# A change to a kernel

A Trainium2 kernel in raw Bass. Each change is traced through the code before it is run; then its result is given, and at the end why.

## The inputs

From the reference program:

~~~python
kernel_name = 'mk_cond_resid_d2_seqx_r2_c85c95'
~~~

The reference program's inputs, by name, type and shape:

~~~text
x: float32 [8, 512, 512]
cond_1024: float32 [8, 512]
L0_cond_base_layer: float32 [512, 512]
L0_cond_w1: float32 [512, 512]
L0_cond_b1: float32 [512]
L0_cond_w2: float32 [512, 8192]
L0_cond_b2: float32 [8192]
L0_cond_ln_g: float32 [512]
L0_cond_ln_b: float32 [512]
L1_cond_router_W: float32 [1024, 8]
L1_cond_router_bias: float32 [8]
L1_cond_w1: float32 [512, 1024]
L1_cond_w3: float32 [512, 1024]
L1_cond_w2: float32 [1024, 512]
L1_cond_W1e: float32 [8, 512, 512]
L1_cond_W2e: float32 [8, 512, 512]
~~~

## The kernel

This version passes the check below. Parts that the changes do not touch are left out, as marked.

~~~python
from contextlib import ExitStack
import concourse.bass as bass
from concourse import mybir
ALU = mybir.AluOpType
ACT = mybir.ActivationFunctionType
F32 = mybir.dt.float32
F32R = mybir.dt.float32r
I32 = mybir.dt.int32
U32 = mybir.dt.uint32
AX = mybir.AxisListType.X
ds = bass.ds
P = 128
TOPK = 2
LN_EPS = 1e-5
GATE_EPS = 1e-9
CH = 512
ROW, EROW, LAST = range(3)
COLS = 3
def build(nc, x, cond, base, cw1, cb1, cw2, cb2, ln_g, ln_b, rw, rb, w1, w3, w2, w1e, w2e, out):
    NB, T, D = x.shape
    KC = D // P
    TT = T // P
    HS = w1.shape[1]
    HC = HS // P
    E, _, HE = w1e.shape
    RK = cw2.shape[1] // (2 * D)
    N = NB * T
    NT = N // P
    GR = TT * P
# ... lines 30 to 32 left out
    PIECES = (2 * KC * HS + HC * D) // PIECE
    GROUPS_MAX = (N * TOPK + E * (GR - 1)) // GR
    SURE = N * TOPK // GR
    TAB = -(-(GROUPS_MAX + 1) // 8) * 8
    assert NB == 8 and T == D == HE == CH and TT == KC == 4 and E == 8 and HS == 1024 and RK == 8
    EARLY = 2
# ... lines 39 to 41 left out
    LOW, SCORES, STACK = 32, 64, 96
    KS = 72
    GB = 2
    GT = GB * TT
# ... lines 46 to 54 stand in the diff
    ys_d = nc.dram_tensor("ys_d", (GROUPS_MAX * GR, D), F32, kind="Internal").ap()
    x_view = x.rearrange("b (t p) d -> p (b t) d", p=P)
    x1_view = x1_d.rearrange("(n p) d -> p n d", p=P)
    out_view = out.rearrange("b (t p) d -> p (b t) d", p=P)
# ... lines 59 to 64 left out
    def row_bc(v, parts):
        return v.rearrange("(a n) -> a n", a=1).broadcast_to([parts, v.shape[0]])
    with ExitStack() as ctx:
        def sb(name, shape, dt=F32, where=ctx):
            return where.enter_context(nc.sbuf_tensor(name, shape, dt))
        def sem(name):
            return ctx.enter_context(nc.semaphore(name))
        M = [ctx.enter_context(nc.psum_tensor(f"M{i}", [P, CH], F32)) for i in range(4)]
        K = [ctx.enter_context(nc.psum_tensor(f"K{i}", [P, CH], F32)) for i in range(2)]
        L = ctx.enter_context(nc.psum_tensor("L", [P, CH], F32))
        Rb = ctx.enter_context(nc.psum_tensor("Rb", [P, CH], F32))
        U = K
        V = [L, Rb]
        G = K + V
# ... lines 79 to 82 left out
        WP, TP, SP_, XWP = M[2], M[3], L, Rb
        with ExitStack() as st:
            w2c = sb("w2c", [P, RING, KC, CC], F32, st)
            with ExitStack() as z:
# ... lines 87 to 94 left out
            XTB = sb("XTB", [P, KC, RK, 2, NB], F32, st)
        with ExitStack() as st:
# ... lines 97 to 99 left out
        with ExitStack() as st:
            sb("piece_hold", [P, KC * QC], F32, st)
            stkb = sb("stkb", [KS, D], F32R, st)
        with ExitStack() as st:
# ... lines 104 to 109 stand in the diff
            bh = sb("bh", [P, KC, D], F32R, st)
            bl = sb("bl", [P, KC, D], F32R, st)
            xtok = sb("xtok", [P, TT, D], F32, st)
            x1tok5 = sb("x1tok5", [P, TT, D], F32, st)
        w2h = sb("w2h", [P, HC, D], F32R)
        w2l = sb("w2l", [P, HC, D], F32R)
# ... lines 116 to 123 left out
        pos_all = sb("pos_all", [P, NT * TOPK])
        pos_int = sb("pos_int", [P, NT * TOPK], I32)
        ypos = sb("ypos", [P, NT * TOPK], I32)
        gate_all = sb("gate_all", [P, NT * TOPK])
# ... lines 128 to 136 left out
        with ExitStack() as st:
# ... lines 138 to 143 left out
            msk = sb("msk", [P, GT, TOPK, E], F32, st)
            tk = sb("tk", [P, GT, TOPK, E], F32, st)
            sg = sb("sg", [P, GT * TOPK], F32, st)
            mkE = sb("mkE", [P, E, GT + 2], F32, st)
            pre = sb("pre", [P, E, GT + 2], F32, st)
            keep = sb("keep", [P, E, GT + 2], F32, st)
            at = sb("at", [P, E, GT + 1], F32, st)
        tw = sb("tw", [P, 12, E])
        twi = sb("twi", [P, 4, E], I32)
# ... lines 153 to 159 stand in the diff
        x1h = sb("x1h", [P, KC, T], F32R)
        x1l = sb("x1l", [P, KC, T], F32R)
        with ExitStack() as st:
            with ExitStack() as z:
                XW = sb("XW", [P, D], F32, z)
# ... lines 165 to 167 left out
            with ExitStack() as z:
# ... lines 169 to 172 left out
        with ExitStack() as st:
            hg = sb("hg", [P, 2, T], F32, st)
            yo = sb("yo", [P, TT, D], F32, st)
        slf = sb("slf", [P, 2, T])
        gTh = sb("gTh", [P, 2, T], F32R)
        gTl = sb("gTl", [P, 2, T], F32R)
# ... lines 179 to 207 left out
        with ExitStack() as st:
# ... lines 209 to 216 left out
            hTl = sb("hTl", [P, KC, GR], F32R, st)
            e2raw = sb("e2raw", [P, KC, D], F32, st)
        with ExitStack() as st:
            xres = sb("xres", [P, TT, D], F32, st)
# ... lines 221 to 228 stand in the diff
        w2c_in = [sem(f"w2c_in{i}") for i in range(RING)]
        wraw_in = [sem(f"wraw_in{i}") for i in range(2)]
        base_in = [sem(f"base_in{k}") for k in range(KC)]
        consts = sem("consts")
        waited = {e.engine: sem(f"waited_{n}") for n, e in
                  (("sp", nc.sync), ("pool", nc.gpsimd), ("dve", nc.vector), ("act", nc.scalar), ("pe", nc.tensor))}
# ... lines 235 to 250 left out
        xw_out = sem("xw_out")
# ... lines 252 to 258 left out
        sb_in = [sem(f"sb_in{i}") for i in range(2)]
# ... lines 260 to 294 left out
        pad_out = sem("pad_out")
        tabs = sem("tabs")
        dt_ = sem("dt")
        dy = sem("dy")
# ... lines 299 to 306 stand in the diff
                self.g_lo = sem(f"g_lo_{tag}")
# ... lines 308 to 313 stand in the diff
        xr_in = sem("xr_in")
        xt_f = sem("xt_f")
        xg_hi = sem("xg_hi")
        xg_lo = sem("xg_lo")
# ... lines 318 to 322 left out
        e2_lo = sem("e2_lo")
# ... lines 324 to 328 left out
        y_sb = sem("y_sb")
        y_out = [sem(f"y_out{i}") for i in range(2)]
        xq_in = sem("xq_in")
        xq_turned = sem("xq_turned")
        xres_in = sem("xres_in")
        xf_hi = sem("xf_hi")
        xf_lo = sem("xf_lo")
        pos_f = sem("pos_f")
        y_in = sem("y_in")
        gate_f = sem("gate_f")
        acc = sem("acc")
        comb = sem("comb")
# ... lines 341 to 357 left out
        K_USES = [("x", 0, 0), ("x", 0, 1), ("x", 0, 3)] + [("x", b, t) for b in range(1, NB) for t in range(TT)]
# ... lines 359 to 363 left out
        def k_free(eng, kind, b, t):
            n = K_AT[kind, b, t] - 2
            if n >= 0:
                was, wb, wt = K_USES[n]
# ... lines 368 to 379 left out
        def value(eng, col, at_, hi, lo=0):
            alone(eng)
            return eng.value_load(tab_i[0:1, ds(at_ * COLS + col, 1)], min_val=lo, max_val=hi)
        H_FREE, Y_FREE, YO_FREE = 2, KC, 16
        def groups(eng, body):
            last = value(eng, LAST, 0, GROUPS_MAX - 1, 1)
# ... lines 386 to 389 left out
        def alone(eng):
            eng.sem_inc(waited[eng.engine], 1)
        def acc_before(m):
            return m * (2 * TT) if isinstance(m, int) and m <= 1 else m * (2 * TT) - TT
        def first(b):
            return isinstance(b, int) and b == 0
# ... lines 396 to 408 left out
        def ffn_act(act, ffn, b, none, after={}, amid={}):
            for h in range(HC):
                n = b * HC + h
                act.wait_ge(ffn.u_ps, n + 1)
                if h >= 2 or not none:
                    act.wait_ge(ffn.g_lo, n - 1)
                nc.scalar.activation(slf[:, h % 2], U[h % 2][:], ACT.Silu).then_inc(ffn.silu, 1)
                if h in amid:
                    amid[h]()
                act.wait_ge(ffn.g_f, n + 1)
                before(act, ffn, b, h, none)
                nc.scalar.copy(gTh[:, h % 2], slf[:, h % 2]).then_inc(ffn.g_hi, 1)
                if h in after:
                    after[h]()
        def ffn_dve(dve, ffn, b, after={}, amid={}):
            for h in range(HC):
                n = b * HC + h
                dve.wait_ge(ffn.silu, n + 1)
                dve.wait_ge(ffn.v_ps, n + 1)
                nc.vector.tensor_tensor(slf[:, h % 2], V[h % 2][:], slf[:, h % 2], ALU.mult).then_inc(ffn.g_f, 1)
                if h in amid:
                    amid[h]()
                dve.wait_ge(ffn.g_hi, n + 1)
                nc.vector.tensor_tensor(gTl[:, h % 2], slf[:, h % 2], gTh[:, h % 2].bitcast(F32),
                                        ALU.subtract).then_inc(ffn.g_lo, 1)
                if h in after:
                    after[h]()
        def load_piece(sp, n):
# ... lines 437 to 439 left out
            if n % 3 < 2:
                src = (w1, w3)[n % 3].rearrange("(k p) c -> p k c", p=P)[:, :, n // 3 * QC:(n // 3 + 1) * QC]
# ... lines 442 to 446 left out
        def ranks(g):
            if g == NG - 1:
                return M[TT - 1][:, 0:(GT + 1) * E]
            at_ = 2 * GT * E + (g % 2) * (GT + 1) * E
            return Rb[:, at_:at_ + (GT + 1) * E]
# ... lines 452 to 457 stand in the diff
                sp.dma_start(dst, src).then_inc(small_in, 16)
            for t in range(TT):
                sp.dma_start(xtok[:, t], x_view[:, t, :]).then_inc(x_in[t], 16)
# ... lines 461 to 469 left out
            def load_x(b, t):
                home, landed, _ = x_home(b)
# ... lines 472 to 558 left out
            def load_rows(g):
                row = value(sp, ROW, g, E * REGION - GR)
                rows = xs_d[ds(row, GR), :].rearrange("(n t) (j f) -> j t n f", t=32, j=4)
# ... lines 562 to 587 left out
            last = value(sp, LAST, 0, GROUPS_MAX - 1, SURE - 1)
# ... lines 589 to 605 left out
            def load_quarters(b):
                alone(sp)
                rows = quarters(b + F0)
                for j in range(4):
                    sp.dma_start(xq[32 * j:32 * j + 32].rearrange("p t i f -> p (t i) f"), rows[j]).then_inc(xq_in, 16)
            load_quarters(0)
            store_y(last, 0)
            store_y(last, 1)
            sp.wait_ge(acc, TT)
            sp.wait_ge(x1_out[HELD], 32)
            sp.dma_start(xres[:], x1_view[:, HELD * TT:(HELD + 1) * TT, :]).then_inc(xres_in, 16)
            sp.wait_ge(xq_turned, TT)
            load_quarters(1)
            sp.wait_ge(comb, TT)
            sp.dma_start(out_view[:, KEPT * TT:(KEPT + 1) * TT, :], total[:]).then_inc(out_st, 16)
            sp.wait_ge(acc, acc_before(1) + TT)
            sp.dma_start(xres[:], x1_view[:, F0 * TT:(F0 + 1) * TT, :]).then_inc(xres_in, 16)
            sp.wait_ge(comb, 2 * TT)
            sp.dma_start(out_view[:, HELD * TT:(HELD + 1) * TT, :], total[:]).then_inc(out_st, 16)
            def fblock(b, ends):
                sp.wait_ge(acc, acc_before(b + 1) + TT)
# ... lines 627 to 633 stand in the diff
                sp.dma_start(out_view[:, ds(b * TT + (F0 - 1) * TT, TT), :], total[:]).then_inc(out_st, 16)
                for t in range(TT if ends else 0):
                    sp.wait_ge(comb, (b + 2) * TT + t + 1)
                    sp.dma_start(out_view[:, (b + F0) * TT + t:(b + F0) * TT + t + 1, :], total[:, t:t + 1]).then_inc(out_st, 16)
            with sp.Fori(1, NF - 1) as b:
                fblock(b, False)
            fblock(NF - 1, True)
            sp.wait_ge(out_st, 16 * (NB - 1 + TT))
        @block.gpsimd
        def _(pool):
            nc.gpsimd.memset(ident[:], 0.0).then_inc(consts, 1)
            nc.gpsimd.memset(ones[:], 1.0).then_inc(consts, 1)
            pool.wait_ge(consts, 2)
            nc.gpsimd.affine_select(out=ident[:], in_=ident[:], compare_op=ALU.not_equal, fill=1.0, base=0,
                                    pattern=[[-1, P]], channel_multiplier=1).then_inc(consts, 1)
            pool.wait_ge(base_lo, KC)
            nc.gpsimd.affine_select(out=upper[:], in_=ones[:], compare_op=ALU.is_gt, fill=0.0, base=0,
                                    pattern=[[1, P]], channel_multiplier=-1).then_inc(consts, 1)
            nc.gpsimd.iota(iota8[:], pattern=[[1, E]], base=0, channel_multiplier=0,
                           allow_small_or_imprecise_dtypes=True).then_inc(consts, 1)
# ... lines 654 to 673 left out
            def load_factors(home, blocks, landed):
                alone(pool)
                for rows, src in (((0, RK), xwh_rows), ((RK, 2 * RK), xwh_rows), ((2 * RK, 3 * RK), xwl_rows),
                                  ((LOW, LOW + RK), xwh_rows)):
                    pool.dma_start(home[rows[0]:rows[1]], src[1][:, blocks]).then_inc(landed, 16)
            pool.wait_ge(xw_hi, 1)
            alone(pool)
            pool.dma_start(xwh_d, XWh[:]).then_inc(xw_out, 16)
            pool.wait_ge(xw_lo, 1)
            alone(pool)
            pool.dma_start(xwl_d, XWl[:]).then_inc(xw_out, 16)
            pool.wait_ge(consts, 17)
            pool.wait_ge(xw_out, 32)
            load_factors(SB, slice(0, EARLY), sb_in[0])
            load_factors(SBx, slice(EARLY, NB), sb_in[1])
            for b in range(NB):
                pool.wait_ge(pos_rdy, b // GB + 1)
                x1_ready(pool, b)
                alone(pool)
                for t in range(TT):
                    for k in range(TOPK):
                        c = (b * TT + t) * TOPK + k
# ... lines 696 to 701 stand in the diff
            pool.wait_ge(ys_zero, 16 * (GROUPS_MAX - SURE))
            for s in range(2):
                pool.wait_ge(y_out[s], last * 16 + (16 + YO_FREE))
            pool.wait_ge(y_ps, last * TT + (TT + Y_FREE))
            alone(pool)
            def gather(b, m):
                nc.gpsimd.tensor_copy(pos_fix[:], ypos[:, ds(b * (TT * TOPK), TT * TOPK)]).then_inc(pos_f, 1)
                pool.wait_ge(pos_f, m + 1)
                if not (isinstance(m, int) and m == 0):
                    pool.wait_ge(comb, m * TT)
                alone(pool)
                for c in range(TT * TOPK):
# ... lines 714 to 716 left out
                    ).then_inc(y_in, 16)
                pool.wait_ge(y_in, (m + 1) * (16 * TT * TOPK))
            gather(KEPT, 0)
# ... lines 720 to 723 left out
        def _(act):
# ... lines 725 to 821 left out
            def cut_e1(g, m):
# ... lines 823 to 826 left out
                nc.scalar.copy(e1h[:, :, cols], e1raw[:, :, cols]).then_inc(e1_hi, 1)
            def cut_e2(g, m):
                act.wait_ge(e2_in, g * 16 + 16)
                act.wait_ge(y_ps, g * TT + Y_FREE)
                nc.scalar.copy(e2h[:, m], e2raw[:, m]).then_inc(e2_hi, 1)
            def cut_x(g, t):
                act.wait_ge(xt_f, g * TT + t + 1)
                if first(g):
                    act.wait_ge(S.v_ps, 2 * HC)
                else:
                    act.wait_ge(h_ps, g * KC)
                nc.scalar.copy(x1h[:, :, t * P:(t + 1) * P], xt[:, t % 2]).then_inc(xg_hi, 1)
            def gelu(g, m):
                act.wait_ge(h_ps, g * KC + m + 1)
                act.wait_ge(ht_lo, g * KC + (m - 1 + H_FREE))
                nc.scalar.activation(hg[:, m % 2], G[m][:], ACT.Gelu).then_inc(h_g, 1)
                act.wait_ge(h_g, g * KC + m + 1)
                act.wait_ge(y_ps, g * TT + Y_FREE)
                nc.scalar.copy(hTh[:, m], hg[:, m % 2]).then_inc(ht_hi, 1)
            def keep_y(g, t):
# ... lines 847 to 855 stand in the diff
            first_rows = {HC - 1: lambda: (cut_x(0, 0), cut_x(0, 1))}
            first_e1 = {2: lambda: (cut_e1(0, 0), cut_e1(0, 1)), 3: lambda: (cut_e1(0, 2), cut_e1(0, 3))}
            ffn_act(act, S, 1, False, first_e1, first_rows)
            act.sem_inc(y_sb, Y_FREE)
            cut_x(0, 2)
            cut_x(0, 3)
            act.wait_ge(S.g_lo, 2 * HC)
            nc.scalar.activation(gelu_on[:], iotap[:], ACT.Gelu).then_inc(a0, 1)
            def pass_group(g, n):
# ... lines 865 to 876 left out
                gelu(g, 3)
                if n is not None:
                    cut_e1(n, 3)
# ... lines 880 to 903 stand in the diff
                n[0] += 1
                ins.then_inc(dt_, 1)
                dve.wait_ge(dt_, n[0])
            tt, ts, red = nc.vector.tensor_tensor, nc.vector.tensor_scalar, nc.vector.tensor_reduce
            cnt, nt, ends, past, rows, t9 = (tw[:, i] for i in (0, 1, 2, 3, 4, 9))
            col = [tab[:, i:i + 1] for i in range(COLS)]
            tmp = [tw[:, 10, i:i + 1] for i in range(2)]
            link(nc.vector.scalar_tensor_tensor(out=cnt, in0=iota8[:], scalar=-float(REGION), in1=taken[:],
                                                op0=ALU.mult, op1=ALU.add))
            link(ts(twi[:, 0], cnt, float(GR - 1), None, ALU.add))
            link(ts(twi[:, 0], twi[:, 0], 9, None, ALU.logical_shift_right))
            link(nc.vector.tensor_copy(nt, twi[:, 0]))
            link(nc.vector.tensor_tensor_scan(ends, ones[:, 0:E], nt, 0.0, ALU.mult, ALU.add))
            link(ts(past, ends, iotap[:, 0:1], None, ALU.is_le))
            link(red(tmp[1], past, AX, ALU.add))
            link(ts(col[EROW], tmp[1], float(E - 1), float(KC), ALU.min, ALU.mult))
            link(ts(rows, nt, -float(GR), float(REGION), ALU.mult, ALU.add))
# ... lines 921 to 928 left out
        def rows_in_ys(dve):
            n = [0]
            def link(ins):
                n[0] += 1
                ins.then_inc(dy, 1)
                dve.wait_ge(dy, n[0])
            tt, ts = nc.vector.tensor_tensor, nc.vector.tensor_scalar
# ... lines 936 to 942 left out
        def gate_weights(dve):
            n = [0]
            def link(ins):
                n[0] += 1
                ins.then_inc(gates, 1)
                dve.wait_ge(gates, n[0])
            tt, ts = nc.vector.tensor_tensor, nc.vector.tensor_scalar
# ... lines 950 to 962 left out
        def _(dve):
            tt, ts = nc.vector.tensor_tensor, nc.vector.tensor_scalar
            n0 = [0]
            def link(ins):
                n0[0] += 1
                ins.then_inc(d0, 1)
                dve.wait_ge(d0, n0[0])
# ... lines 970 to 984 left out
            def st_lo(b):
                dve.wait_ge(s_hi, b + 1)
                rows = slice(LOW, LOW + RK)
# ... lines 988 to 1228 left out
            for t in range(TT):
                dve.wait_ge(S.sum_ps, t + 1)
                for j in range(4):
                    own = x1tok[i][:, t].rearrange("p (j c f) -> p j c f", j=4, c=KC)[:, j]
                    ins = nc.vector.scalar_tensor_tensor(
# ... lines 1234 to 1269 left out
            last = groups(dve, pass_group)
            def prepare(b, m):
                nc.vector.tensor_copy(gate_fix[:], gate_all[:, ds(b * (TT * TOPK), TT * TOPK)]).then_inc(gate_f, 1)
                dve.wait_ge(gate_f, m + 1)
                dve.wait_ge(xres_in, m * 16 + 16)
                if not first(m):
                    dve.wait_ge(out_st, m * 16)
            def fused(t, part, scale, n, done_):
                if n is not None:
                    dve.wait_ge(acc, n)
                    ins = nc.vector.scalar_tensor_tensor(out=total[:, t], in0=part, scalar=scale, in1=total[:, t],
                                                         op0=ALU.mult, op1=ALU.add)
                else:
                    for j in range(4):
                        ins = nc.vector.scalar_tensor_tensor(
# ... lines 1285 to 1287 left out
                            op0=ALU.mult, op1=ALU.add)
                ins.then_inc(done_, 1)
            def add_shared(t, of, n, done_):
                if isinstance(of, int) and of == 0:
                    dve.wait_ge(S.sum_ps, TT + t + 1)
                else:
                    dve.wait_ge(F.sum_ps, of * TT - 2 * TT + (t + 1))
                fused(t, M[t][:], 1.0 / 3, n, done_)
# ... lines 1296 to 1339 stand in the diff
        def _(pe):
            mm = nc.tensor.matmul
            def mm3(o, ah, al, bh_, bl_, start, stop):
                mm(o, ah, bh_, start=start, stop=False)
                mm(o, ah, bl_, start=False, stop=False)
                return mm(o, al, bh_, start=False, stop=stop)
            def turn8(dst, at_, src, k):
                return nc.tensor.transpose(dst[:, at_ + k * 8:at_ + (k + 1) * 8], src[:, k * P:(k + 1) * P], ident[0:8, 0:8])
            def xtr_part(b, t, c):
# ... lines 1349 to 1353 left out
                bank = k_bank("x", b, t)
                last_mm = nc.tensor.transpose(bank[:, c * P:(c + 1) * P], home[:, t, c * P:(c + 1) * P], ident[:])
                if c == KC - 1:
                    last_mm.then_inc(xt_ps, 1)
# ... lines 1358 to 1360 left out
            def base_half(b, t, half, between=lambda n: None):
# ... lines 1362 to 1374 left out
                rows = slice(t * P, (t + 1) * P)
                for i in range(2):
# ... lines 1377 to 1381 left out
                    last_mm = mm(bank[:], xh[:, c, rows], bl[:, c], start=False, stop=(c == KC - 1 and b < EARLY))
# ... lines 1383 to 1385 left out
            def pair(t, c, between=lambda n: None):
                xh, xl = xT[0]
                rows = slice(t * P, (t + 1) * P)
# ... lines 1389 to 1396 left out
                last_mm = mm(M[t][:], xh[:, c, rows], bl[:, c], start=False, stop=(c == KC - 1))
# ... lines 1398 to 1412 left out
            def scores(b):
# ... lines 1414 to 1420 left out
                for k in range(KC):
                    mm(s_bank(b)[0:STACK, :], SA[:, k, b], xh[:, k], start=(k == 0), stop=False)
                    last_mm = mm(s_bank(b)[0:STACK, :], SA[:, k, b], xl[:, k], start=False, stop=(k == KC - 1))
# ... lines 1424 to 1571 left out
            def ffn(S, b, xh, xl, banks, x_ready, sum_free, w13_ready=lambda h, i: None, w2_ready=lambda h: None, ups_first=False,
                    before_sums=lambda: None):
                def sums(h):
                    pe.wait_ge(S.g_lo, b * HC + h + 1)
                    w2_ready(h)
                    for t in range(TT):
                        if h == 0:
                            sum_free(t)
                        rows = slice(t * P, (t + 1) * P)
                        s_ = h % 2
                        last_mm = mm3(M[t][:], gTh[:, s_, rows], gTl[:, s_, rows], w2h[:, h], w2l[:, h], h == 0, h == HC - 1)
                        if h == HC - 1:
                            last_mm.then_inc(S.sum_ps, 1)
                    if h < HC - 1:
                        last_mm.then_inc(S.o_ps, 1)
                for h in range(HC):
                    n = b * HC + h
                    if h >= 2 or banks is None:
                        pe.wait_ge(S.silu, n - 1)
                        pe.wait_ge(S.g_f, n - 1)
                    part, cols = h * P // QC, slice(h * P % QC, h * P % QC + P)
                    for i, (bank, s_) in enumerate(((U[h % 2], S.u_ps), (V[h % 2], S.v_ps))):
                        w13_ready(h, i)
                        if h < 2 and banks is not None:
                            banks(h, i)
                        for k in range(KC):
                            if h == 0 and i == 0:
                                x_ready(k)
                            last_mm = mm3(bank[:], w13h[:, i, part, k, cols], w13l[:, i, part, k, cols], xh[:, k], xl[:, k],
                                          k == 0, k == KC - 1)
                        last_mm.then_inc(s_, 1)
                    if ups_first and h == HC - 2:
                        continue
                    if ups_first and h == HC - 1:
                        sums(HC - 3)
                    if h == 1:
                        before_sums()
                    if h > 0:
                        sums(h - 1)
                sums(HC - 1)
# ... lines 1612 to 1627 left out
            def mm1(g):
                pe.wait_ge(xg_lo, g * TT + TT)
                for m in range(KC):
# ... lines 1631 to 1633 left out
                    for k in range(KC):
                        last_mm = mm3(G[m][:], e1h[:, k, cols], e1l[:, k, cols], x1h[:, k], x1l[:, k], k == 0, k == KC - 1)
                    last_mm.then_inc(h_ps, 1)
            def mm2(g):
                for m in range(KC):
                    pe.wait_ge(ht_lo, g * KC + (m + 1 + H_FREE))
                    pe.wait_ge(e2_lo, g * KC + m + 1)
                    for t in range(TT):
                        if m == 0:
                            pe.wait_ge(h_g, g * KC + t + 1)
                        rows = slice(t * P, (t + 1) * P)
                        last_mm = mm3(G[t][:], hTh[:, m, rows], hTl[:, m, rows], e2h[:, m], e2l[:, m], m == 0, m == KC - 1)
                        if m == KC - 1:
                            last_mm.then_inc(y_ps, 1)
            pe.sem_inc(y_ps, Y_FREE)
            pe.wait_ge(tab_in, 16)
            pe.wait_ge(S.silu, 2 * HC)
            pe.wait_ge(S.g_f, 2 * HC)
            def pass_group(g, n):
# ... lines 1653 to 1667 stand in the diff
_OUTS = [((8, 512, 512), 'float32')]
def kernel(**inputs):
    import numpy as _np
    import concourse.bacc as _bacc
# ... lines 1672 to 1675 left out
    for name in _INS:
        a = _np.ascontiguousarray(inputs[name])
        arrays[f"in_{name}_dram"] = a
        args.append(nc.dram_tensor(f"in_{name}_dram", a.shape, _mybir.dt.from_np(a.dtype), kind="ExternalInput").ap())
    for i, (shape, dtype) in enumerate(_OUTS):
        dt = _mybir.dt.from_np(_np.dtype(dtype))
        args.append(nc.dram_tensor(f"out_{i}_dram", shape, dt, kind="ExternalOutput").ap())
# ... lines 1683 to 1686 left out
~~~

## The check

Each version is built for the chip and then run in the instruction-level simulator with its race detector on. The run must end, and the outputs must be finite and agree with the reference within bounds. A version can fail by a data race, a semaphore race, a deadlock, NaN or inf, wrong values, a read of memory that it has not written, or a refusal by the build. The simulator fills memory that was never written with NaN and refuses most reads of bytes that still belong to an earlier tile.

## Change 1, to the kernel above

~~~diff
--- before.py
+++ after.py
@@ -46,9 +46,15 @@
     NG = NB // GB
     NF = NB - 2
     HELD, KEPT = 0, 1
+    NP = 7
+    HT = T // 2
+    UP1_A, SUM_2, DIF_3, SUM_1, UP1_B, UP3_B, DIF_4, UP3_A = range(8)
+    STREAMED = (1, 2, 3, 5, 6, 7)
+    SPLIT = float(2 ** 12 + 1)
     F0 = 2
     xwh_d = nc.dram_tensor("xwh_d", (P, D), F32R, kind="Internal").ap()
     xwl_d = nc.dram_tensor("xwl_d", (P, D), F32R, kind="Internal").ap()
+    wide_d = nc.dram_tensor("wide_d", (len(STREAMED), P, 2 * NP * 2 * P), F32, kind="Internal").ap()
     x1_d = nc.dram_tensor("x1_d", (N, D), F32, kind="Internal").ap()
     xs_d = nc.dram_tensor("xs_d", (E * REGION, D), F32, kind="Internal").ap()
     tab_d = nc.dram_tensor("tab_d", (TAB, COLS), I32, kind="Internal").ap()
@@ -104,6 +110,15 @@
             sb("ring_hold", [P, 2 * KC * CC + KC * QC], F32, st)
             SBx = sb("SBx", [KS, NB - EARLY, D], F32R, st)
         xtok_b = w2c[:, 0, 2:4, :].rearrange("p k (u d) -> p (k u) d", u=2)
+        with ExitStack() as st:
+            wide = [sb(f"wide{i}", [P, 2, NP, 2, P], F32R, st) for i in range(4)]
+            parts = sb("parts", [P, 8, 2, P], F32, st)
+        with ExitStack() as st:
+            cuts = [sb(f"cuts{i}", [P, 2, NP, 2, P], F32, st) for i in range(4)]
+        with ExitStack() as st:
+            sb("wide_hold", [P, 4 * 2 * NP * 2 * P], F32, st)
+            xsum = sb("xsum", [P, 2, 2, HT], F32, st)
+            vv = sb("vv", [P, 2, T], F32, st)
         w13h = sb("w13h", [P, 2, HS // QC, KC, QC], F32R)
         w13l = sb("w13l", [P, 2, HS // QC, KC, QC], F32R)
         with ExitStack() as st:
@@ -153,7 +168,8 @@
         step = sb("step", [P, NT * TOPK])
         slots = sb("slots", [P, NT * TOPK])
         tab_i = sb("tab_i", [1, TAB * COLS], I32)
-        sb("route_hold", [P, 704])
+        xdif = sb("xdif", [P, 2, HT])
+        sb("route_hold", [P, 704 - 2 * HT])
         with ExitStack() as st:
             SA = sb("SA", [P, KC, NB, STACK], F32R, st)
             SB = sb("SB", [KS, 2, D], F32R, st)
@@ -221,8 +237,28 @@
             total = sb("total", [P, TT, D], F32, st)
             x1raw = sb("x1raw", [P, KC, TT, P], F32, st)
             xq = sb("xq", [P, TT, 4, P], F32, st)
-            sb("sum_hold", [P, 5, CH * 2], F32, st)
+            xmh, xml = [sb("xmh0", [P, 2, HT], F32R, st)], [sb("xml0", [P, 2, HT], F32R, st)]
+            wide.append(sb("wide4", [P, 2, NP, 2, P], F32R, st))
+            m1s = sb("m1s", [P, HT], F32, st)
+            sb("sum_hold", [P, HT], F32, st)
             yb = sb("yb", [P, TT * TOPK, D], F32, st)
+            for i in (1, 2):
+                xmh.append(sb(f"xmh{i}", [P, 2, HT], F32R, st))
+                xml.append(sb(f"xml{i}", [P, 2, HT], F32R, st))
+        def halves(v, c):
+            return v[:, c].rearrange("p (k n) -> p k n", k=2)
+        def raw(k, n):
+            return x1raw[:, 2 * k:2 * k + 2, 2 * n:2 * n + 2].rearrange("p k t n -> p k (t n)")
+        XM = [(halves(x1h, 0), halves(x1l, 0), raw(0, 0), 4), (halves(x1h, 1), halves(x1l, 1), xsum[:, 1], 6),
+              (xmh[0][:], xml[0][:], raw(0, 1), 7), (halves(x1h, 2), halves(x1l, 2), xsum[:, 0], 5),
+              (halves(x1h, 3), halves(x1l, 3), raw(1, 0), 4), (xmh[1][:], xml[1][:], xdif[:], 8),
+              (xmh[2][:], xml[2][:], raw(1, 1), 4)]
+        MADE, MIXES = 8, 7
+        def place(h, i):
+            n = (NP * h + i) % 8
+            return G[n % TT][:, n // TT * HT:n // TT * HT + HT]
+        def home_of(h):
+            return {0: 0, 4: 1, 1: 2, 5: 2, 2: 3, 6: 3, 3: 4, 7: 4}[h]
         small_in = sem("small_in")
         net_in = sem("net_in")
         late_in = sem("late_in")
@@ -299,8 +335,9 @@
         ys_zero = sem("ys_zero")
         class Ffn:
             def __init__(self, tag):
-                self.u_ps = sem(f"u_ps_{tag}")
-                self.v_ps = sem(f"v_ps_{tag}")
+                if tag == "s":
+                    self.u_ps = sem(f"u_ps_{tag}")
+                    self.v_ps = sem(f"v_ps_{tag}")
                 self.silu = sem(f"silu_{tag}")
                 self.g_f = sem(f"g_f_{tag}")
                 self.g_hi = sem(f"g_hi_{tag}")
@@ -308,6 +345,12 @@
                 self.o_ps = sem(f"o_ps_{tag}")
                 self.sum_ps = sem(f"sum_ps_{tag}")
         S, F = Ffn("s"), Ffn("f")
+        prod_ps = sem("prod_ps")
+        m1_sb = sem("m1_sb")
+        mixed = sem("mixed")
+        wide_in = [sem(f"wide_in{i}") for i in range(3)]
+        raw_in, RAW_0 = sb_in[1], 64
+        wide_out, WIDE_0 = xw_out, 32
         gates = sem("gates")
         tab_out = sem("tab_out")
         tab_in = sem("tab_in")
@@ -452,6 +495,7 @@
         CHOSEN_IN, RANK_IN = (2, 3, 5), (3, 4, 6)
         PIECE_AT = {(6, 1): 0, (7, 4): 1}
         PIECE_AFTER = {0: (3, 4), 1: (5, 6), 2: (7, 8), 3: (9,), 4: (10,), 5: (11,)}
+        WIDE_DONE = 17 + 8 * HC
         @block.sync
         def _(sp):
             for dst, src in ((craw[:], cond), (lng[:], row_bc(ln_g, 8)), (lnb[:], row_bc(ln_b, 8))):
@@ -627,7 +671,7 @@
                 alone(sp)
                 sp.dma_start(xres[:], x1_view[:, ds(b * TT + F0 * TT, TT), :]).then_inc(xres_in, 16)
                 if not ends:
-                    sp.wait_ge(xq_turned, b * TT + TT)
+                    sp.wait_ge(xq_turned, b * MADE + TT)
                     load_quarters(b + 1)
                 sp.wait_ge(comb, (b + 2) * TT)
                 alone(sp)
@@ -696,6 +740,38 @@
                         pool.indirect_dma_start(
                             out=xs_d, out_offset=bass.IndirectOffsetOnAxis(ap=pos_int[:, c:c + 1].bitcast(U32), axis=0),
                             in_=x1tok[b][:, t, :], in_offset=None).then_inc(scat[b], 16)
+            n_p = [17]
+            def link(ins):
+                n_p[0] += 1
+                ins.then_inc(consts, 1)
+                pool.wait_ge(consts, n_p[0])
+            pool.wait_ge(raw_in, RAW_0)
+            pool.wait_ge(S.v_ps, 2 * HC)
+            stored = {}
+            for i, h in enumerate((3, 5, 6, 7, 1, 2, 0, 4)):
+                alone(pool)
+                for at_, w, k in ((UP1_A, w1, 0), (UP1_B, w1, 1), (UP3_A, w3, 0), (UP3_B, w3, 1)):
+                    pool.dma_start(parts[:, at_], w.rearrange("(k p) c -> p k c", p=P)[:, 2 * k:2 * k + 2, h * P:(h + 1) * P]
+                                   ).then_inc(raw_in, 16)
+                pool.wait_ge(raw_in, RAW_0 + 64 * (i + 1))
+                for to, a, b, op in ((SUM_1, UP3_A, UP3_B, ALU.add), (SUM_2, SUM_1, UP1_A, ALU.subtract),
+                                     (DIF_3, UP1_A, UP3_A, ALU.subtract), (DIF_4, UP1_B, SUM_2, ALU.subtract)):
+                    link(nc.gpsimd.tensor_tensor(parts[:, to], parts[:, a], parts[:, b], op))
+                slot = {0: 0, 4: 1}.get(h, 2 + i % 2)
+                if slot in stored:
+                    pool.wait_ge(wide_out, WIDE_0 + 16 * stored[slot])
+                hi, lo, all_ = wide[slot][:, 0], wide[slot][:, 1], parts[:, 0:NP]
+                big, less = cuts[slot][:, 0], cuts[slot][:, 1]
+                link(nc.gpsimd.tensor_scalar(big, all_, SPLIT, None, ALU.mult))
+                link(nc.gpsimd.tensor_tensor(less, big, all_, ALU.subtract))
+                link(nc.gpsimd.tensor_tensor(hi, big, less, ALU.subtract))
+                link(nc.gpsimd.tensor_tensor(lo, all_, hi.bitcast(F32), ALU.subtract))
+                if h in STREAMED:
+                    alone(pool)
+                    pool.dma_start(wide_d[STREAMED.index(h)], wide[slot][:].rearrange("p a i k c -> p (a i k c)").bitcast(F32)
+                                   ).then_inc(wide_out, 16)
+                    stored[slot] = len(stored) + 1 if slot not in stored else max(stored.values()) + 1
+            assert n_p[0] == WIDE_DONE
             pool.wait_ge(tab_in, 16)
             last = value(pool, LAST, 0, GROUPS_MAX - 1, 1)
             pool.wait_ge(tabs, 3)
@@ -847,9 +923,12 @@
                 act.wait_ge(y_ps, g * TT + (t + 1 + Y_FREE))
                 act.wait_ge(y_out[t // 2], g * 16 + YO_FREE)
                 nc.scalar.copy(yo[:, t], G[t][:]).then_inc(y_sb, 1)
-            def cut_x1(b):
-                for c in range(KC):
-                    nc.scalar.copy(x1h[:, c], x1raw[:, c].rearrange("p t n -> p (t n)")).then_inc(xf_hi, 1)
+            def cut_x1(b, i, free=True):
+                hi, _, of, made = XM[i]
+                act.wait_ge(xq_turned, b * MADE + made)
+                if free:
+                    act.wait_ge(prod_ps, b * (NP * HC) + (i + 1 - NP))
+                nc.scalar.copy(hi, of).then_inc(xf_hi, 1)
             after = {h: lambda h=h: [cut_piece(n) for n in PIECE_AFTER[h]] for h in PIECE_AFTER}
             after[6] = cut_kept
             ffn_act(act, S, 0, True, after)
@@ -880,24 +959,57 @@
                     for t in range(TT):
                         cut_x(n, t)
                 else:
-                    act.wait_ge(xq_turned, TT)
                     act.wait_ge(h_ps, g * KC + KC)
-                    cut_x1(0)
+                    act.wait_ge(e2_lo, g * KC + KC)
+                    for i in range(NP):
+                        cut_x1(0, i, False)
                 for t in range(TT):
                     keep_y(g, t)
             last = groups(act, pass_group)
-            def fblock(b):
-                if first(b):
-                    for s in range(2):
-                        act.wait_ge(y_out[s], last * 16 + (16 + YO_FREE))
-                else:
-                    act.wait_ge(xq_turned, b * TT + TT)
-                    act.wait_ge(F.v_ps, b * HC)
-                    cut_x1(b)
-                ffn_act(act, F, b, first(b))
-            fblock(0)
-            with act.Fori(1, NF) as b:
-                fblock(b)
+            def load_wide(h):
+                alone(act)
+                act.dma_start(wide[home_of(h)][:].rearrange("p a i k c -> p (a i k c)").bitcast(F32), wide_d[STREAMED.index(h)]
+                              ).then_inc(wide_in[home_of(h) - 2], 16)
+            for s_ in range(2):
+                act.wait_ge(y_out[s_], last * 16 + (16 + YO_FREE))
+            act.wait_ge(wide_out, WIDE_0 + 16 * len(STREAMED))
+            load_wide(3)
+            def end_gate(b, h):
+                act.wait_ge(mixed, b * (MIXES * HC) + (MIXES * h + MIXES))
+                nc.scalar.activation(slf[:, h % 2], slf[:, h % 2], ACT.Silu).then_inc(F.silu, 1)
+            def split_gate(b, h):
+                act.wait_ge(F.g_f, b * HC + (h + 1))
+                if h >= 2:
+                    act.wait_ge(F.o_ps, b * (HC - 1) + (h - 1))
+                elif not first(b):
+                    act.wait_ge(*((F.o_ps, b * (HC - 1)) if h == 0 else (F.sum_ps, b * TT)))
+                nc.scalar.copy(gTh[:, h % 2], slf[:, h % 2]).then_inc(F.g_hi, 1)
+            def fblock(b, ends):
+                for h in range(HC):
+                    none = first(b) and h == 0
+                    was = (b, h - 1) if h > 0 else (b - 1, HC - 1)
+                    if not none:
+                        end_gate(*was)
+                        if was[1] in (1, 2, 3):
+                            load_wide(was[1] + 4)
+                        if was[1] in (5, 6, 7) and not (ends and h > 0):
+                            load_wide(was[1] - 4)
+                    act.wait_ge(prod_ps, b * (NP * HC) + (NP * h + 1))
+                    nc.scalar.copy(m1s[:], place(h, 0)).then_inc(m1_sb, 1)
+                    if not none:
+                        split_gate(*was)
+                    if h == 0 and not first(b):
+                        for i in (5, 6):
+                            cut_x1(b, i)
+                    if h == HC - 1 and not ends:
+                        for i in range(5):
+                            cut_x1(b + 1, i)
+            fblock(0, False)
+            with act.Fori(1, NF - 1) as b:
+                fblock(b, False)
+            fblock(NF - 1, True)
+            end_gate(NF - 1, HC - 1)
+            split_gate(NF - 1, HC - 1)
         def tables(dve):
             n = [0]
             def link(ins):
@@ -1296,44 +1408,123 @@
             def add_expert(t, k, n, done_):
                 c = t * TOPK + k
                 fused(t, yb[:, c], gate_fix[:, c:c + 1], n, done_)
-            def start_sum(b, m):
-                prepare(b, m)
-                for t in range(TT):
+            def start_sum(m, ts_):
+                for t in ts_:
                     add_shared(t, m, None, acc)
-            def end_sum(m):
-                dve.wait_ge(y_in, m * (16 * TT * TOPK) + 16 * TT * TOPK)
-                for k in range(TOPK):
-                    for t in range(TT):
-                        add_expert(t, k, acc_before(m) + (k * TT + t + 1), acc if k == 0 else comb)
-            def whole_sum(b, m, ends):
-                prepare(b, m)
-                dve.wait_ge(y_in, (m + 1) * (16 * TT * TOPK))
-                for k in range(TOPK):
-                    for t in range(TT):
-                        add_expert(t, k, acc_before(m) + t + 1 if k > 0 else None, ends if k > 0 else acc)
-            def turn_block(b):
-                dve.wait_ge(xq_in, b * 64 + 64)
-                if not first(b):
-                    dve.wait_ge(xf_hi, b * KC)
-                for t in range(TT):
-                    nc.vector.transpose(x1raw[:, :, t].rearrange("p c (i n) -> p i c n", i=4),
-                                        xq[:, t].rearrange("p i (c f) -> p i c f", c=KC)).then_inc(xq_turned, 1)
-            def cut_block(b):
-                for c in range(KC):
-                    dve.wait_ge(xf_hi, b * KC + c + 1)
-                    tt(x1l[:, c], x1raw[:, c].rearrange("p t n -> p (t n)"), x1h[:, c].bitcast(F32),
-                       ALU.subtract).then_inc(xf_lo, 1)
-            turn_block(0)
-            cut_block(0)
-            start_sum(KEPT, 0)
-            ffn_dve(dve, F, 0, {2: lambda: end_sum(0), 3: lambda: turn_block(1), 5: lambda: whole_sum(HELD, 1, comb)})
-            cut_block(1)
-            start_sum(F0, 2)
+            def end_sum(m, n):
+                if isinstance(n, int) and n == 0:
+                    dve.wait_ge(y_in, m * (16 * TT * TOPK) + 16 * TT * TOPK)
+                k, t = divmod(n, TT)
+                add_expert(t, k, acc_before(m) + (k * TT + t + 1), acc if k == 0 else comb)
+            def whole_sum(b, m, n, ends):
+                k, t = divmod(n, TT)
+                if n == 0:
+                    prepare(b, m)
+                    dve.wait_ge(y_in, (m + 1) * (16 * TT * TOPK))
+                add_expert(t, k, acc_before(m) + t + 1 if k > 0 else None, ends if k > 0 else acc)
+            def turn_tile(b, t):
+                if t == 0:
+                    dve.wait_ge(xq_in, b * 64 + 64)
+                    if not first(b):
+                        dve.wait_ge(xf_hi, b * NP)
+                nc.vector.transpose(x1raw[:, :, t].rearrange("p c (i n) -> p i c n", i=4),
+                                    xq[:, t].rearrange("p i (c f) -> p i c f", c=KC)).then_inc(xq_turned, 1)
+            def mix_x(b, i):
+                dve.wait_ge(xq_turned, b * MADE + (TT + i))
+                to, a, c = ((xsum[:, 0], raw(0, 1), raw(0, 0)), (xsum[:, 1], raw(1, 1), xsum[:, 0]),
+                            (raw(0, 1), raw(1, 1), raw(0, 1)), (xdif[:], raw(1, 0), xsum[:, 1]))[i]
+                tt(to, a, c, ALU.subtract).then_inc(xq_turned, 1)
+            def cut_x1(b, i):
+                hi, lo, of, _ = XM[i]
+                dve.wait_ge(xf_hi, b * NP + (i + 1))
+                tt(lo, of, hi.bitcast(F32), ALU.subtract).then_inc(xf_lo, 1)
+            def mix(b, h, i, to, other):
+                dve.wait_ge(prod_ps, b * (NP * HC) + (NP * h + i + 1))
+                tt(to, place(h, i), other, ALU.add).then_inc(mixed, 1)
+            def end_gate(b, h):
+                mix(b, h, 6, slf[:, h % 2, HT:T], slf[:, h % 2, HT:T])
+            def by_silu(b, h):
+                dve.wait_ge(F.silu, b * HC + (h + 1))
+                tt(slf[:, h % 2], vv[:, h % 2], slf[:, h % 2], ALU.mult).then_inc(F.g_f, 1)
+            def fblock(b, work):
+                for h in range(HC):
+                    none = first(b) and h == 0
+                    was = (b, h - 1) if h > 0 else (b - 1, HC - 1)
+                    s1, s2 = slf[:, h % 2, 0:HT], slf[:, h % 2, HT:T]
+                    v1, v2 = vv[:, h % 2, 0:HT], vv[:, h % 2, HT:T]
+                    todo = work.get(h, {})
+                    if not none:
+                        end_gate(*was)
+                    todo.get("first", lambda: None)()
+                    if not none:
+                        by_silu(*was)
+                    todo.get("second", lambda: None)()
+                    if not none:
+                        split_gate(*was)
+                    dve.wait_ge(m1_sb, b * HC + (h + 1))
+                    mix(b, h, 1, s2, m1s[:])
+                    dve.wait_ge(mixed, b * (MIXES * HC) + (MIXES * h + 1))
+                    mix(b, h, 2, v1, s2)
+                    dve.wait_ge(mixed, b * (MIXES * HC) + (MIXES * h + 2))
+                    mix(b, h, 3, v2, v1)
+                    mix(b, h, 3, s2, s2)
+                    todo.get("third", lambda: None)()
+                    mix(b, h, 4, s1, m1s[:])
+                    dve.wait_ge(mixed, b * (MIXES * HC) + (MIXES * h + 3))
+                    mix(b, h, 5, v1, v1)
+                    todo.get("last", lambda: None)()
+            def split_gate(b, h):
+                dve.wait_ge(F.g_hi, b * HC + (h + 1))
+                tt(gTl[:, h % 2], slf[:, h % 2], gTh[:, h % 2].bitcast(F32), ALU.subtract).then_inc(F.g_lo, 1)
+            def all_of(*calls):
+                def run():
+                    for f, *a in calls:
+                        f(*a)
+                return run
+            for t in range(TT):
+                turn_tile(0, t)
+            dve.wait_ge(consts, WIDE_DONE)
+            for i in range(4):
+                mix_x(0, i)
+            for i in range(NP):
+                cut_x1(0, i)
+            prepare(KEPT, 0)
+            start_sum(0, range(TT))
+            ends_0 = [(end_sum, 0, n) for n in range(2 * TT)]
+            held = [(whole_sum, HELD, 1, n, comb) for n in range(2 * TT)]
+            turns_1 = [(turn_tile, 1, t) for t in range(TT)]
+            mix_1 = [(mix_x, 1, i) for i in range(4)]
+            fblock(0, {2: {"third": all_of(*ends_0[0:2]), "last": all_of(*ends_0[2:4])},
+                       3: {"third": all_of(*ends_0[4:6]), "last": all_of(*ends_0[6:8])},
+                       4: {"third": all_of(*turns_1[0:2]), "last": all_of(*turns_1[2:4])},
+                       5: {"third": all_of(*mix_1[0:2]), "last": all_of(*mix_1[2:4])},
+                       6: {"third": all_of(*held[0:2]), "last": all_of(*held[2:8])},
+                       7: {"third": all_of((cut_x1, 1, 0), (cut_x1, 1, 1)), "last": all_of((cut_x1, 1, 2), (cut_x1, 1, 3))}})
+            def head(b):
+                return {0: {"first": all_of((cut_x1, b, 4)), "third": all_of((cut_x1, b, 5)),
+                            "last": all_of((cut_x1, b, 6), (prepare, b + (F0 - 1), b + 1), (start_sum, b + 1, (0, 1)))},
+                        1: {"second": all_of((start_sum, b + 1, (2,))), "third": all_of((start_sum, b + 1, (3,)))}}
             with dve.Fori(1, NF - 1) as b:
-                ffn_dve(dve, F, b, {2: lambda: end_sum(b + 1), 4: lambda: turn_block(b + 1)})
-                cut_block(b + 1)
-                start_sum(b + F0, b + 2)
-            ffn_dve(dve, F, NF - 1, {2: lambda: end_sum(NF), HC - 3: lambda: whole_sum(NF - 1 + F0, NF + 1, acc)})
+                ends = [(end_sum, b + 1, n) for n in range(2 * TT)]
+                fblock(b, {**head(b),
+                           **{h: {"third": all_of((turn_tile, b + 1, h - 2)), "last": all_of(*ends[2 * h - 4:2 * h - 2])}
+                              for h in range(2, 6)},
+                           6: {"third": all_of((mix_x, b + 1, 0), (mix_x, b + 1, 1)),
+                               "last": all_of((mix_x, b + 1, 2), (mix_x, b + 1, 3))},
+                           7: {"third": all_of((cut_x1, b + 1, 0), (cut_x1, b + 1, 1)),
+                               "last": all_of((cut_x1, b + 1, 2), (cut_x1, b + 1, 3))}})
+            ends = [(end_sum, NF, n) for n in range(2 * TT)]
+            whole = [(whole_sum, NF - 1 + F0, NF + 1, n, acc) for n in range(2 * TT)]
+            fblock(NF - 1, {**head(NF - 1),
+                            2: {"third": all_of(*ends[0:2]), "last": all_of(*ends[2:4])},
+                            3: {"third": all_of(*ends[4:6]), "last": all_of(*ends[6:8])},
+                            6: {"third": all_of(*whole[0:2]), "last": all_of(*whole[2:4])},
+                            7: {"third": all_of(*whole[4:6])}})
+            end_gate(NF - 1, HC - 1)
+            by_silu(NF - 1, HC - 1)
+            split_gate(NF - 1, HC - 1)
+            for f, *a in whole[6:8]:
+                f(*a)
             for t in range(TT):
                 add_shared(t, NF + 1, acc_before(NF + 1) + (TT + t + 1), comb)
         @block.tensor
@@ -1653,15 +1844,56 @@
                 mm1(g)
                 mm2(g)
             last = groups(pe, pass_group)
-            def banks_f(h, i):
-                t = G.index((U, V)[i][h])
-                pe.wait_ge(y_sb, last * TT + (t + 1 + Y_FREE))
-            def fblock(b):
-                ffn(F, b, x1h, x1l, banks_f if first(b) else None, lambda k: pe.wait_ge(xf_lo, b * KC + k + 1),
-                    lambda t: pe.wait_ge(acc, t + 1 if first(b) else acc_before(b + 1) + (t + 1)))
-            fblock(0)
-            with pe.Fori(1, NF) as b:
-                fblock(b)
+            def down(b, h, ts_):
+                pe.wait_ge(F.g_lo, b * HC + (h + 1))
+                for t in ts_:
+                    if h == 0:
+                        pe.wait_ge(acc, t + 1 if first(b) else acc_before(b + 1) + (t + 1))
+                    rows, s_ = slice(t * P, (t + 1) * P), h % 2
+                    last_mm = mm3(M[t][:], gTh[:, s_, rows], gTl[:, s_, rows], w2h[:, h], w2l[:, h], h == 0, h == HC - 1)
+                    if h == HC - 1:
+                        last_mm.then_inc(F.sum_ps, 1)
+                    elif t == TT - 1:
+                        last_mm.then_inc(F.o_ps, 1)
+            def free(b, h, i):
+                n = NP * h + i
+                if first(b) and n < 8:
+                    pe.wait_ge(y_sb, last * TT + (n % TT + 1 + Y_FREE))
+                elif i == 0:
+                    pe.wait_ge(mixed, b * (MIXES * HC) + MIXES * (h - 1))
+                elif i == 1:
+                    pe.wait_ge(m1_sb, b * HC + h)
+                else:
+                    pe.wait_ge(mixed, b * (MIXES * HC) + (MIXES * (h - 1) + (1, 2, 4, 5, 6)[i - 2]))
+            def product(b, h, i):
+                if h == 0:
+                    pe.wait_ge(xf_lo, b * NP + (i + 1))
+                free(b, h, i)
+                hi, lo, w = *XM[i][0:2], wide[home_of(h)]
+                for k in range(2):
+                    last_mm = mm3(place(h, i), w[:, 0, i, k], w[:, 1, i, k], hi[:, k], lo[:, k], k == 0, k == 1)
+                last_mm.then_inc(prod_ps, 1)
+            def wide_ready(b, h):
+                if home_of(h) < 2:
+                    return
+                j, n = home_of(h) - 2, (0 if h < 4 else 1) + (1 if home_of(h) == 4 else 0)
+                if not (first(b) and n == 0):
+                    pe.wait_ge(wide_in[j], b * 32 + 16 * n)
+            def fblock(b, ends):
+                for h in range(HC):
+                    none = first(b) and h == 0
+                    was = (b, h - 1) if h > 0 else (b - 1, HC - 1)
+                    wide_ready(b, h)
+                    for i in range(NP):
+                        product(b, h, i)
+                        if not none and i >= 4 and i % 2 == 0:
+                            down(*was, (0, 1) if i == 4 else (2, 3))
+            pe.wait_ge(consts, WIDE_DONE)
+            fblock(0, False)
+            with pe.Fori(1, NF - 1) as b:
+                fblock(b, False)
+            fblock(NF - 1, True)
+            down(NF - 1, HC - 1, range(TT))
 _INS = ['x', 'cond_1024', 'L0_cond_base_layer', 'L0_cond_w1', 'L0_cond_b1', 'L0_cond_w2', 'L0_cond_b2', 'L0_cond_ln_g',
         'L0_cond_ln_b', 'L1_cond_router_W', 'L1_cond_router_bias', 'L1_cond_w1', 'L1_cond_w3', 'L1_cond_w2',
         'L1_cond_W1e', 'L1_cond_W2e']
~~~

### Trace

1. The diff, in order.
- Constants NP=7, HT=256, part indices and the DRAM tensor `wide_d`.
- SBUF overlays: `wide` 0-3, `parts`, `cuts`, `xsum`, `vv` over the bytes of `w13h`/`w13l`; `xdif` in `route_hold`; `xmh*`, `xml*`, `wide4`, `m1s` in the last region.
- `XM`, `place`, `home_of`.
- Semaphores `prod_ps`, `m1_sb`, `mixed`, `wide_in`; `raw_in` reuses `sb_in[1]`, and `wide_out` reuses `xw_out`.
- sync: the `xq_turned` wait uses MADE=8.
- pool: builds and stores eight sets of weights.
- act: `cut_x1`, `load_wide`, a new `fblock`.
- dve: tile turning, mixing, a new `fblock`.
- pe: seven half-width products per h, `down`, `wide_ready`.

2. Space. `wide` 0-3 take 4*3584 = 14336 floats and `parts` 2048, 16384 in all. `w13h` plus `w13l` take 2*8192 = 16384, so the overlay is exact. `xsum` (1024) and `vv` (1024) fill the `parts` bytes after `wide_hold`. `sum_hold` was 5120 floats; 512+512+3584+256+256 = 5120. After `yb` another 2048 floats follow; the other members of that union are partly unseen, so no total can be formed.

3. Is the seven-product algebra right? With A11=UP1_A, A12=UP1_B, A21=UP3_A, A22=UP3_B, pool makes S1=A21+A22, S2=S1-A11, S3=A11-A21, S4=A12-S2. DVE makes T1=B12-B11, T2=B22-T1, T3=B22-B12 and xdif=B21-T2. The mixes give s1=M1+A12*B21, s2=M1+S2*T2+S1*T1+S4*B22, v1=M1+S2*T2+S3*T3+A22*(B21-T2) and v2=M1+S2*T2+S3*T3+S1*T1. These are the four wanted blocks. `all_of((cut_x1, b, 4))` receives one tuple, so its unpacking works.

4. When may pool write `wide`? `pool.wait_ge(S.v_ps, 2 * HC)` follows the last shared up product, the last reader of `w13h`/`w13l`. `big` lies on `hi` and `less` on `lo`. `hi = big - less` overwrites `big` element for element after a link wait, and `lo` overwrites `less`, which is no longer needed. Eight links per h give 17+64 = WIDE_DONE.

5. `raw_in`: 64 from the SBx loads, then four DMAs per h, waited for at 128, 192 and so on. Each wait takes everything issued so far, so partial counts cannot deceive it.

6. `wide_out` starts at 32, also fully waited for. The order is h = 3,5,6,7,1,2 with slots 2,3,2,3,2,3.
- i=0: h=3 stores from slot 2, `stored[2]=1`.
- i=1: h=5 stores from slot 3, `stored[3]=2`. There is no `wide_out` wait, as slot 3 is new.
- i=2: h=6 returns to slot 2 and waits for `WIDE_0 + 16 * 1` = 48.

Is only one store outstanding there? Between the h=3 store and this wait pool waits on `raw_in` and `consts` alone. Neither covers a store to `wide_d`. So both stores can be in flight, and both raise `xw_out`. A total of 48 can be made of part of each, or of the h=5 store alone.

7. Does the shared Pool queue order them? The Trainium skill's page "DMA: Bandwidth & Descriptors" says that nothing orders DMAs across the 16 engines. It also says that two DMAs in flight on one semaphore can meet the earlier one's threshold with the later one's increments, and asks for one semaphore per in-flight slot. The wait for 48 is exactly that case. `multiply` into `cuts[2]` can then overwrite bytes the h=3 store still reads. The same recurs at 64 for h=7 (h=5 and h=6 in flight), at 80 for h=1 and at 96 for h=2. The name `multiply` was inexact: the line is `nc.gpsimd.tensor_scalar(big, all_, SPLIT, None, ALU.mult)`.

8. Final residency: h=1 stays in slot 2, h=2 in slot 3, h=0 and 4 in slots 0 and 1, which matches `home_of`. ACT waits for 32+96 before `load_wide(3)`, a full count.

9. `wide_in`: home 4 receives h=3, then 7, then 3. PE waits 16, 32, then 48 at b=1. Home 2 waits 16 for h=5 and 32 for h=1 at b=1. Each reload follows the mixes of the previous user, so one load per semaphore is in flight.

10. PSUM reuse. `place` puts n and n+4 in the two halves of one bank, n and n+8 in the same half. For equal halves, `free` waits on the right readers: i=6 waits for mix six of h-1, i=5 for five, i=1 for `m1_sb`. Is the other half ordered? Product (0,0,0) is read by ACT from `G[0]` columns 0-255 after `prod_ps` 1. Product (0,0,4) writes `G[0]` columns 256-511, and its `free` waits for `y_sb` only. No line orders that PE write with the ACT read. The page "PSUM — Partial Sum Buffer" says that disjoint columns of one bank and quadrant collide too. This is a possible second fault, if the checker works at bank level.

11. The start flag of product 4 clears bits over the bank but not data. Product 0 is already complete, so its values survive.

12. DVE chain on slf. Mix 3 writes s2 as increment 4 of `mixed`. The last wait before `end_gate` is for 3, and `end_gate` then reads s2 after waiting for `prod_ps` only. PE's product 6 waits for mixes of h-1. So s2 is read without a wait on its writer. Two DVE operations lie between; the page "VectorE: DVE Perf Modes" reports one intervening operation removing the measured staleness, yet the neighbouring v1 accesses carry a wait at the same distance. A strict detector would report this. `by_silu` is covered through `F.silu`, which follows mix seven.

13. Cuts: `xf_hi` and `xf_lo` count 7 per block. ACT's cut of i waits for `prod_ps` of the previous block's last h, product i. `turn_tile` waits for `xf_hi` b*7. It does not wait for DVE's own earlier cuts, but later `acc` and `mixed` waits follow those on the same engine.

14. Weighing. Counts, algebra and overlays hold. The earliest open place in time is pool's wait for `wide_out` 48: two stores share the semaphore with nothing between them, on every schedule of issue. The bank halves and the unwaited s2 read come later, in the first F block. The kernel otherwise gives each in-flight slot its own semaphore (`y_out`, `wraw_in`, `w2c_in`), and this one does not. The forecast is a semaphore race on `xw_out`, with a data race as the next candidate.

Verdict before the run: it fails with a semaphore race (chance of passing: 25 in 100).

### Result

The version failed with a data race.

~~~text
PsumBankConflict: PSUM bank conflict (core 0): Activation READ(K0) and the earlier PE WRITE(K0) both use PSUM bank 4, partitions 0-31, and nothing orders them: the earlier instruction is PE instruction #3091 and engine Activation is only synchronized with PE instructions through #3067.
Prior Instruction I-6449 :  PE Matmult out=[dt.float32@K0_set+256:[[512, 128], [1, 256]]] in=[dt.float32r@x1h_set+1792:[[2048, 128], [1, 256]], dt.float32r@wide0_set+2944:[[3584, 128], [1, 128]]] start_tensor_calc=False stop_tensor_calc=True tile_size=(128, 128) tile_position=(0, 0)  update:S[prod_ps]++1
Current Instruction I-1988 : ACT TensorCopy wait:S[prod_ps]>=1 out=[dt.float32@m1s_set:[[256, 128], [1, 256]]] in=[dt.float32@K0_set:[[512, 128], [1, 256]]]  update:S[m1_sb]++1
~~~

## Trying a fix

Step 10 found it: PE #3091 ends product 4 in K0+256 while Activation's `m1s` copy reads K0, synchronized only through #3067, product 0's end. `free` must await product n-4's readers. Steps 6 and 12 name two unordered places, also mended: `wide_out` and s2.

~~~diff
--- before.py
+++ after.py
@@ -760,5 +760,5 @@
                 slot = {0: 0, 4: 1}.get(h, 2 + i % 2)
                 if slot in stored:
-                    pool.wait_ge(wide_out, WIDE_0 + 16 * stored[slot])
+                    pool.wait_ge(wide_out, WIDE_0 + 16 * max(stored.values()))
                 hi, lo, all_ = wide[slot][:, 0], wide[slot][:, 1], parts[:, 0:NP]
                 big, less = cuts[slot][:, 0], cuts[slot][:, 1]
@@ -1443,4 +1443,5 @@
                 tt(to, place(h, i), other, ALU.add).then_inc(mixed, 1)
             def end_gate(b, h):
+                dve.wait_ge(mixed, b * (MIXES * HC) + (MIXES * h + 4))
                 mix(b, h, 6, slf[:, h % 2, HT:T], slf[:, h % 2, HT:T])
             def by_silu(b, h):
@@ -1858,12 +1859,12 @@
             def free(b, h, i):
                 n = NP * h + i
-                if first(b) and n < 8:
+                if first(b) and n < TT:
                     pe.wait_ge(y_sb, last * TT + (n % TT + 1 + Y_FREE))
-                elif i == 0:
-                    pe.wait_ge(mixed, b * (MIXES * HC) + MIXES * (h - 1))
-                elif i == 1:
-                    pe.wait_ge(m1_sb, b * HC + h)
+                elif i < 4:
+                    pe.wait_ge(mixed, b * (MIXES * HC) + (MIXES * (h - 1) + (4 + i)))
+                elif i == 4:
+                    pe.wait_ge(m1_sb, b * HC + (h + 1))
                 else:
-                    pe.wait_ge(mixed, b * (MIXES * HC) + (MIXES * (h - 1) + (1, 2, 4, 5, 6)[i - 2]))
+                    pe.wait_ge(mixed, b * (MIXES * HC) + (MIXES * h + (i - 4)))
             def product(b, h, i):
                 if h == 0:
~~~

Each product now waits for every reader of the product four earlier, the last one in its bank, so neither half is written during a read; program order covers the product eight earlier. The tighter window risks a deadlock, but products 5 and 6 need only mixes 1 and 2 of their own h, which need products 1 and 2 and the previous gate. The two other waits add no count. A second fault in the unseen lines or later blocks remains the main risk. Chance of passing: 77 in 100.

The patched version passed the check.

The run bears out the new waits in `free`; the patched version was not run on a chip. It cures the fault and gives up overlap: PE may run four products ahead, not eight. The s2 wait was not run alone, so its need is not proven.

"two unordered places" is false for `wide_out`, where the new wait adds nothing. "Each product" omits block 0's first four (`y_sb`); "need only" omits `xf_lo` at h=0 and the waits of `down` that PE meets before product 5.

## Why change 1 failed

The rule is the PSUM page's: two engines may not use one bank and quadrant at the same time, even at disjoint columns.

Before the change the F block ran `ffn`: one product filled a whole bank, and PE refilled it only after waiting for `silu` and `g_f`.

A run on a chip could go wrong: the page gives `PSUM_COLLISION`, status 1004 and wrong read data where the accesses overlap in time. Whether they would here is not run.

The trace in hindsight. Step 10 reached the exact pair but called it "possible", "if the checker works at bank level". The PSUM page names bank × quadrant, whatever the columns, so for a chip the order was needed whatever the checker does.

Steps 6, 7 and 14 went wrong. "Neither covers a store to `wide_d`" was assumed. The next h's four loads leave on the same Pool queue after the store, and `pool.wait_ge(raw_in, RAW_0 + 64 * (i + 1))` takes their full count before the next store. By the DMA page, all 16 engines post on SWDGE, and each engine's increment lands after that engine's earlier writes, the store's own increment included; a later packet's write on a ring also follows an earlier packet's read. So the h=3 store is done before h=5's is issued, and both are done before the wait for 48.

Step 1 has pool store eight sets of weights; it builds eight and stores the six of `STREAMED`. Step 12's missing wait was real, and the patched `end_gate` adds it. Whether the detector would have reported it is not run.

To carry over. When a change packs two results into one PSUM bank, check each engine's reads and writes there against those of the other engines in the same bank and quadrant, whatever the columns. Before calling a shared DMA semaphore racy, check whether a full wait on later DMAs of the same Pool queue already covers the earlier ones.
